# A change to a kernel

A Trainium2 kernel in raw Bass. Each change is traced through the code before it is run; then its result is given, and at the end why.

## The inputs

From the reference program:

~~~python
kernel_name = 'mk_macaron_d1_jaxref_r4_767e16'
_drawn_inputs = setup_inputs
def setup_inputs(seed: int=0):
    np.random.seed(seed)
    _w = jnp.asarray
    def _L0_attn_setup():
        import jax, jax.numpy as jnp
        import numpy as np
        EMBED = 256
        HEADS = 16
        key = jax.random.key(seed)
        ks = jax.random.split(key, 6)
        N, S = (1, 1024)
        half = EMBED // 2
        x = jax.random.normal(ks[0], (N, S, EMBED), dtype=jnp.float32)
        Wq = jax.random.normal(ks[1], (half, half), dtype=jnp.float32) * 0.02
        Wk = jax.random.normal(ks[2], (half, half), dtype=jnp.float32) * 0.02
        Wv = jax.random.normal(ks[3], (half, half), dtype=jnp.float32) * 0.02
        Wo = jax.random.normal(ks[4], (EMBED, half), dtype=jnp.float32) * 0.02
        bo = jnp.zeros((EMBED,), dtype=jnp.float32)
        return {'x': x, 'Wq': Wq, 'Wk': Wk, 'Wv': Wv, 'Wo': Wo, 'bo': bo}
    _L0_attn_in = _L0_attn_setup()
    def _L0_ffn_setup():
        import jax, jax.numpy as jnp
        import numpy as np
        B, N, D = (4, 512, 256)
        SPARSITY = 0.01
        key = jax.random.key(seed)
        k1, k2, k3 = jax.random.split(key, 3)
        x = jax.random.normal(k1, (B, N, D), dtype=jnp.float32)
        spatial = jax.random.normal(k2, (D, D), dtype=jnp.float32) * 0.02
        freq = jnp.fft.fft(spatial, axis=-1)
        k = int(D * SPARSITY)
        mag = jnp.abs(freq)
        kth = jax.lax.top_k(mag, k)[0][:, -1:]
        w_sparse = jnp.where(mag >= kth, freq, 0.0 + 0j)
        bias = jax.random.normal(k3, (D,), dtype=jnp.float32) * 0.01
        return {'x': x, 'w_freq_real': jnp.real(w_sparse).astype(jnp.float32), 'w_freq_imag': jnp.imag(w_sparse).astype(jnp.float32), 'bias': bias}
    _L0_ffn_in = _L0_ffn_setup()
    _d = {'L0_attn_x': _L0_attn_in['x'], 'L0_attn_Wq': _L0_attn_in['Wq'], 'L0_attn_Wk': _L0_attn_in['Wk'], 'L0_attn_Wv': _L0_attn_in['Wv'], 'L0_attn_Wo': _L0_attn_in['Wo'], 'L0_attn_bo': _L0_attn_in['bo'], 'L0_ffn_w_freq_real': _L0_ffn_in['w_freq_real'], 'L0_ffn_w_freq_imag': _L0_ffn_in['w_freq_imag'], 'L0_ffn_bias': _L0_ffn_in['bias']}
    _x0 = _d['L0_attn_x']
    _d['L0_attn_x'] = jax.random.normal(jax.random.fold_in(jax.random.key(seed), 1), (8, 512, 256), dtype=_x0.dtype)
    del _x0
    return _d
def setup_inputs(seed=0):
    import zlib
    import numpy as np
    out = dict(_drawn_inputs(seed))
    spreads = {'L0_attn_bo': (0.0, 0.1)}
    factors = {'L0_attn_Wq': 8.0,
     'L0_attn_Wk': 8.0,
     'L0_attn_Wv': 8.0,
     'L0_attn_Wo': 8.0,
     'L0_ffn_bias': 6.884}
    for name, (base, spread) in spreads.items():
        noise = np.random.default_rng([zlib.crc32(name.encode()), seed]).standard_normal(out[name].shape)
        drawn = base * np.exp(spread * noise) if base else spread * noise
        out[name] = jnp.asarray(drawn.astype(out[name].dtype))
    for name, factor in factors.items():
        out[name] = (out[name] * factor).astype(out[name].dtype)
    return out
~~~

## The kernel

This version passes the check below. Parts that the changes do not touch are left out, as marked.

~~~python
import concourse.bass as bass
from concourse import mybir
from contextlib import ExitStack
import math
F32 = mybir.dt.float32
F32R = mybir.dt.float32r
BF16 = mybir.dt.bfloat16
I32 = mybir.dt.int32
ALU = mybir.AluOpType
ACT = mybir.ActivationFunctionType
AX = mybir.AxisListType
B, S, E = 8, 512, 256
H, Dh = 16, 8
HD = H * Dh
P = 128
T = S // P
C = E // P
PARTS = 2
TERMS = PARTS * PARTS
ROWS = TERMS * Dh
LANES = P // ROWS
SLOTS = H // LANES
ROW_SIGNALS = 16 * 2 * PARTS * LANES
EPS = 1e-5
SCORE_SCALE = 1.0 / float(E // H) ** 0.5
SAFE_SCORE = 60.0
SAFE_PRODUCT = (SAFE_SCORE / SCORE_SCALE) ** 2 / 1.05
NORM_POWER = -0.5
QUADS = 16
PAIRS = 2 * QUADS
PRING = 4
SRING = 3
HALF = E // 2 + 1
COL = 32
DEN = 2 * Dh
LEFT, RIGHT = 0, 1
STEADY = {0: [("V_0", 1, RIGHT), ("F1_0a", 2, LEFT)], 1: [("F1_0", 2, LEFT), ("V_1", 1, RIGHT)],
# ... lines 38 to 43 left out
BEGIN = {0: [("LT", 1, LEFT)], 1: [("KT_0", 1, LEFT)], 2: [("KT_1", 1, LEFT)],
# ... lines 45 to 48 left out
END = {2: [("WO_0", -1, LEFT), ("WO_1", -1, RIGHT)], 3: [("WO_2", -1, LEFT), ("WO_3", -1, RIGHT)],
       9: [("F2_0a", -1, LEFT), ("F2_0", -1, LEFT)], 10: [("F2_1a", -1, LEFT)], 11: [("F2_1", -1, LEFT)],
       12: [("F2_2a", -1, LEFT), ("F2_2", -1, LEFT)], 13: [("F2_3a", -1, LEFT)], 14: [("F2_3", -1, LEFT)]}
GUARD_SLOT = 12
GUARD_STEPS = 4
PROLOGUE, EPILOGUE = -1, B
def slots_of(it):
    if it == PROLOGUE:
        jobs = [(f"F1_{t}", 1) for t in range(T)] + [(name, 1) for name in ("LT", "KT", "QT", "V", "N", "NT")]
        jobs += [(f"F1_{t}", 2) for t in range(T)]
        return {s: [(name, d, LEFT)] for s, (name, d) in enumerate(jobs)}
    if it == EPILOGUE:
        jobs = [[("WO_0", -1, LEFT), ("WO_1", -1, RIGHT)], [("WO_2", -1, LEFT), ("WO_3", -1, RIGHT)]]
        return dict(enumerate(jobs + [[(f"F2_{t}", -1, LEFT)] for t in range(T)]))
    table = BEGIN if it == 0 else END if it == B - 1 else STEADY
    return {s: [(name, d, half) for name, d, half in jobs if it + d < B] for s, jobs in table.items()}
ALL_JOBS = [(it, s, name, it + d, half) for it in range(PROLOGUE, EPILOGUE + 1)
            for s, jobs in sorted(slots_of(it).items()) for name, d, half in jobs]
HALF_OF = {(name, b): half for _, _, name, b, half in ALL_JOBS}
ORDER = [(it, s, name, b) for it, s, name, b, _ in ALL_JOBS if name[-1] != "a"]
INDEX = {(name, b): n for n, (_, _, name, b) in enumerate(ORDER)}
LAST_EARLY = INDEX["NT", 0]
LAST_AHEAD = INDEX["F1_3", 1]
READY = [(name, b) for _, _, name, b, _ in ALL_JOBS if not LAST_EARLY < INDEX[name.rstrip("a"), b] <= LAST_AHEAD]
def evac_count(name, b):
    return INDEX[name, b] + 1
def last_count(kind, b):
    return evac_count(kind if b == 0 else f"{kind}_1", b)
def ready_count(name, b):
    return READY.index((name, b)) + 1
def jobs_at(it, s):
    return [(name, b) for at, slot, name, b, _ in ALL_JOBS if (at, slot) == (it, s)]
def evacuated_at(it, s):
    return [(name, b) for name, b in jobs_at(it, s) if name[-1] != "a"]
def slot_of(name, b):
    return next((it, s) for it, s, other, at, _ in ALL_JOBS if (other, at) == (name, b))
def count_of_slots_to(it, s):
    return len([1 for at, slot, _, _ in ORDER if (at, slot) <= (it, s)])
def quad_units(s):
    g, par, kt = s // 8, (s % 8) // 4, s % 4
    return g, par, kt, [8 * g + 2 * j + par for j in range(LANES)]
def place(h):
    return (h % 8) // 2, 2 * (h // 8) + h % 2
POWERS = [(-math.log(2.0)) ** k / math.factorial(k) for k in range(8)]
SLOT_MM = 3 * LANES
SLOT_TAKEN = 1 + LANES + 1 + 2 * LANES
SLOT_ALONE = 2 * LANES + len(POWERS) + 3
TILE_MM = SLOTS * SLOT_MM + 2
TILE_TAKEN = SLOTS * SLOT_TAKEN + 2
EXACT_MM = T * TILE_MM
EXACT_TAKEN = T * TILE_TAKEN
EXACT_ALONE = T * SLOTS * SLOT_ALONE
WHOLE = float(3 << 22) + 127.0
def build_macaron(nc, x, x_t, wq_t, wk_t, wv_t, wo_rows, bo, w_re, w_im, bias, cos_var, sin_tab, ident_in,
# ... lines 103 to 106 left out
    q_scr = nc.dram_tensor("q_scr", [PARTS, Dh, H, S], F32, kind="Internal").ap()
    k_scr = nc.dram_tensor("k_scr", [H, Dh, PARTS, S], F32, kind="Internal").ap()
    left_scr = nc.dram_tensor("left_scr", [P // 32, 32, HD // 32, T * 32], F32, kind="Internal").ap()
    x2_scr = nc.dram_tensor("x2_scr", [P // 32, 32, E // 32, T * 32], F32, kind="Internal").ap()
    ctx = ExitStack()
    with ctx:
        def sb(name, shape, dt=F32):
            return ctx.enter_context(nc.sbuf_tensor(name, shape, dt))
        def sem(name):
            return ctx.enter_context(nc.semaphore(name))
# ... lines 117 to 139 left out
        x2 = sb("x2", [P, T, E])
# ... lines 141 to 154 left out
        QS = [sb(f"QS{i}", [P, SLOTS, S]) for i in range(2)]
        KS = [sb(f"KS{i}", [P, SLOTS, S]) for i in range(2)]
        VS = [sb(f"VS{i}", [P, T, H, COL]) for i in range(2)]
# ... lines 158 to 179 left out
        scores = [ctx.enter_context(nc.psum_tensor(f"scores{i}", [P, 2, S], F32)) for i in range(SRING)]
        ot = ctx.enter_context(nc.psum_tensor("ot", [P, S], F32))
        misc = ctx.enter_context(nc.psum_tensor("misc", [P, S], F32))
# ... lines 183 to 200 left out
        evacuated = sem("evacuated")
# ... lines 202 to 214 left out
        x2b_done = sem("x2b_done")
# ... lines 216 to 239 left out
        def wait(eng, s, value):
            if value > 0:
                eng.wait_ge(s, value)
        def half_bank(bank):
            return bank[:, 0:C * HALF].rearrange("p (c e) -> p c e", c=C)
        def bank_of(name, b):
            key = name.rstrip("a"), b
            n = INDEX[key]
            if n <= LAST_EARLY:
                return [misc[:, :], ot[:, :], scores[2][:, 0, :], scores[2][:, 1, :]][n % 4]
            if n <= LAST_AHEAD:
                return scores[0][:, (n - LAST_EARLY - 1) // 2, :]
            if b == B - 1 and name[:2] == "WO":
                return [misc[:, :], scores[1][:, 0, :]][int(name[-1]) // 2]
            if b == B - 1 and name[:2] == "F2":
                return [scores[1][:, 1, :], scores[2][:, 0, :], scores[2][:, 1, :], ot[:, :]][int(name[-1])]
            return misc[:, :]
        def half_of(name, b):
            n = INDEX[name.rstrip("a"), b]
            half = (n - LAST_EARLY - 1) % 2 if LAST_EARLY < n <= LAST_AHEAD else HALF_OF[name, b]
            return bank_of(name, b)[:, half * E:(half + 1) * E]
        def store_k(eng):
            eng.dma_start(k_scr.rearrange("h d j s -> (h d) j s"), kp[:, :, :]).then_inc(k_stored, 16)
        def store_q(eng):
            eng.dma_start(q_scr.rearrange("i d h s -> (d h) i s"), qp[:, :, :]).then_inc(q_stored, 16)
        def k_rows(eng, par, slots, lane, loaded):
            heads = slice(SLOTS * lane + slots.start, SLOTS * lane + slots.stop)
            for i in range(PARTS):
                first = ROWS * lane + PARTS * Dh * i
                eng.dma_start(KS[par][first:first + PARTS * Dh, slots, :],
                              k_scr[heads].rearrange("h d j s -> (d j) h s")).then_inc(loaded, 16)
        def q_rows(eng, par, slots, lane, loaded):
            heads = slice(SLOTS * lane + slots.start, SLOTS * lane + slots.stop)
            for j in range(PARTS):
                first = ROWS * lane + j
                eng.dma_start(QS[par][first:ROWS * (lane + 1):PARTS, slots, :],
                              q_scr[:, :, heads, :].rearrange("i d h s -> (i d) h s")).then_inc(loaded, 16)
        @block.sync
        def _(sp):
            def load_x(b):
                wait(sp, evacuated, evac_count("F1_3", b - 2) if b >= 2 else 0)
                sp.dma_start(x_in[b % 2][:, :, :].rearrange("p t e -> p (t e)"), x_v[b]).then_inc(x_loaded[b % 2], 16)
                sp.dma_start(xT_in[b % 2][:, :, :], xt_v[b]).then_inc(xt_loaded[b % 2], 16)
            def first_rows():
                sp.wait_ge(evacuated, last_count("KT", 0))
                store_k(sp)
                sp.wait_ge(k_stored, 16)
                for lane in range(2):
                    k_rows(sp, 0, slice(0, 1), lane, first_rows_in)
                sp.wait_ge(q_stored, 16)
                for lane in range(2):
                    q_rows(sp, 0, slice(0, 1), lane, first_rows_in)
                for lane in range(2):
                    k_rows(sp, 0, slice(1, SLOTS), lane, second_rows_in)
                for lane in range(LANES):
                    q_rows(sp, 0, slice(1, SLOTS), lane, second_rows_in)
            def k_out(b):
                sp.wait_ge(evacuated, last_count("KT", b))
                if b == 1:
                    for loaded in (first_rows_in, second_rows_in):
                        sp.wait_ge(loaded, ROW_SIGNALS)
                wait(sp, rows_loaded, ROW_SIGNALS * (b - 1))
                store_k(sp)
            def k_in(b):
                wait(sp, quad_done, QUADS * (b - 1))
                sp.wait_ge(k_stored, 16 * (b + 1))
                for lane in range(LANES):
                    k_rows(sp, b % 2, slice(0, SLOTS), lane, rows_loaded)
            def q_out(b):
                sp.wait_ge(evacuated, last_count("QT", b))
                store_q(sp)
            def q_in(b, lanes):
                sp.wait_ge(q_stored, 16 * (b + 1))
                for lane in lanes:
                    q_rows(sp, b % 2, slice(0, SLOTS), lane, rows_loaded)
            def x2_through(b):
                sp.wait_ge(x2_turned, b + 1)
                wait(sp, xT_loaded, 16 * b)
                sp.dma_start(x2_scr.rearrange("g f k s -> (g f) (k s)"),
                             x2_blocks[:, :, :, :].rearrange("p k t s -> p (k t s)")).then_inc(x2_stored, 16)
            def xT_in_from(b):
                wait(sp, evacuated, evac_count("F2_3", b - 1) if b else 0)
                sp.wait_ge(x2_stored, 16 * (b + 1))
                sp.dma_start(xT[:, :, :, :, :].rearrange("p c g t s -> p c g (t s)"),
                             x2_scr.rearrange("g f (k c) s -> (f k) c g s", c=C)).then_inc(xT_loaded, 16)
            def left_through(b):
                sp.wait_ge(left_turned, b - 1)
                wait(sp, left_loaded, 16 * (b - 2))
                sp.dma_start(left_scr.rearrange("g f k s -> (g f) (k s)"),
                             left_blocks[:, :, :, :].rearrange("p k t s -> p (k t s)")).then_inc(left_stored, 16)
            def leftT_in(b):
                for kind in ("V", "QT"):
                    sp.wait_ge(evacuated, last_count(kind, b - 1))
                sp.wait_ge(left_stored, 16 * (b - 1))
                sp.dma_start(leftT[:, :].rearrange("p (g s) -> p g s", g=P // 32),
                             left_scr.rearrange("g f k s -> (f k) g s")).then_inc(left_loaded, 16)
            def store_out(b, i):
                sp.wait_ge(evacuated, evac_count(f"F2_{2 * i + 1}", b))
                sp.dma_start(out_v[b][:, 2 * i * E:2 * (i + 1) * E],
                             x_out[:, 2 * i:2 * i + 2, :].rearrange("p t e -> p (t e)")).then_inc(out_stored, 16)
            def store_last_out(b):
                for t in range(T):
                    sp.wait_ge(evacuated, evac_count(f"F2_{t}", b))
                    sp.dma_start(out_v[b][:, t * E:(t + 1) * E], x_out[:, t, :]).then_inc(out_stored, 16)
            sp.dma_start(wre_sb[:, :, :], w_re.rearrange("(c p) e -> p c e", p=P)).then_inc(re_loaded, 16)
            sp.dma_start(wim_sb[:, :, :], w_im.rearrange("(c p) e -> p c e", p=P)).then_inc(im_loaded, 16)
            load_x(0)
            sp.dma_start(x_in[1][:, :, :].rearrange("p t e -> p (t e)"), x_v[1]).then_inc(x_loaded[1], 16)
            sp.dma_start(ident[:, :], ident_in).then_inc(ident_loaded, 16)
            sp.dma_start(wk_sb[:, :], wk_t).then_inc(small_loaded, 16)
            sp.dma_start(wq_sb[:, :], wq_t).then_inc(small_loaded, 16)
            sp.dma_start(head_ones[:, :], head_ones_in).then_inc(small_loaded, 16)
            sp.dma_start(wv_sb[:, :], wv_t).then_inc(small_loaded, 16)
            sp.dma_start(xT_in[1][:, :, :], xt_v[1]).then_inc(xt_loaded[1], 16)
            sp.dma_start(bo_sb[:, :], bo.partition_broadcast(P)).then_inc(late_loaded, 16)
            sp.dma_start(wo_sb[:, :], wo_rows).then_inc(late_loaded, 16)
            load_x(2)
            first_rows()
            for it in range(B):
                if it == 0:
                    k_out(1)
                if it + 1 < B:
                    k_in(it + 1)
                if it >= 1:
                    x2_through(it - 1)
                    xT_in_from(it - 1)
                if it >= 1 and it + 3 < B:
                    load_x(it + 3)
                if it + 1 < B:
                    q_out(it + 1)
                if it == 0:
                    load_x(3)
                if it + 2 < B:
                    left_through(it + 2)
                if it + 1 < B:
                    q_in(it + 1, range(0, 2))
                if it + 2 < B:
                    leftT_in(it + 2)
                if it + 1 < B:
                    q_in(it + 1, range(2, LANES))
                if it >= 1:
                    store_out(it - 1, 0)
                if it + 2 < B:
                    k_out(it + 2)
                if it >= 1:
                    store_out(it - 1, 1)
            store_last_out(B - 1)
            sp.wait_ge(out_stored, 32 * (B - 1) + 16 * T)
        @block.gpsimd
        def _(pool):
            nc.gpsimd.memset(power[:, :], NORM_POWER).then_inc(consts_set, 1)
            for i in range(2):
                nc.gpsimd.memset(VS[i][:, :, :, :], 0.0).then_inc(consts_set, 1)
            nc.gpsimd.memset(v_slot[:, :, :, Dh:2 * Dh], 1.0).then_inc(v_ones, 1)
            pool.wait_ge(consts_set, 3)
            for i in range(2):
                for par in range(2):
                    nc.gpsimd.memset(VS[i][:, :, par::2, DEN + Dh * par:DEN + Dh * (par + 1)], 1.0).then_inc(consts_set, 1)
            def rstd_of(k, count, tiles=slice(0, T)):
                to = rstd[k][(count - 1) % len(rstd[k])]
                pool.wait_ge(mv_done[k], count)
                nc.gpsimd.tensor_scalar(veps[k][:, tiles], mv[k][:, tiles, 1], EPS, None, ALU.add).then_inc(veps_done[k], 1)
                pool.wait_ge(veps_done[k], count)
                nc.gpsimd.tensor_tensor(to[:, tiles], veps[k][:, tiles], power[:, tiles], ALU.pow).then_inc(rstd_done[k], 1)
            def add_row(dst, src, row, done, tiles=slice(0, T)):
                nc.gpsimd.tensor_tensor(dst[:, tiles, :], src[:, tiles, :],
                                        row[:, :].unsqueeze(1).to_broadcast([P, tiles.stop - tiles.start, E]),
                                        ALU.add).then_inc(done, 1)
            def square(parts, sq, step, b):
                pool.wait_ge(step, 2 * (b + 1))
                nc.gpsimd.tensor_tensor(sq[:, :], parts[:, 0, :], parts[:, 0, :], ALU.mult).then_inc(sq_done, 1)
            def add_rows(dst, src, row, done):
                nc.gpsimd.tensor_tensor(dst[:, 0:2, :], src[:, 0:2, :], row[:, :].unsqueeze(1).to_broadcast([P, 2, E]), ALU.add)
                add_row(dst, src, row, done, slice(2, T))
            def end_of(b):
                wait(pool, out_stored, 32 * b)
                add_rows(x_out, x2, half_bias, x2b_done)
            def begin_x2(b):
                pool.wait_ge(evacuated, evac_count("F1_3", b))
                pool.wait_ge(guarded, b + 1)
                if b >= 1:
                    pool.wait_ge(x2_turned, b)
                    pool.wait_ge(x2b_done, b)
                add_rows(x2, x1[b % 3], bo_sb, x2_begun)
            def next_x(b):
                rstd_of(0, b + 1)
                add_rows(x_in[b % 2], x_in[b % 2], half_bias, xb_done)
            pool.wait_ge(bias_set, 1)
            pool.wait_ge(x_loaded[0], 16)
            add_row(x1[0], x_in[0], half_bias, early_biased, slice(0, 2))
            rstd_of(0, 1)
            add_row(x1[0], x_in[0], half_bias, xb_done, slice(2, T))
            pool.wait_ge(x_loaded[1], 16)
            add_rows(x1[1], x_in[1], half_bias, xb_done)
            rstd_of(1, 1)
            rstd_of(0, 2)
            square(kp, sq_k, kp_step, 0)
            square(qp, sq_q, qp_step, 0)
            rstd_of(1, 2)
            pool.wait_ge(late_loaded, 32)
            begin_x2(0)
            next_x(2)
            square(kp, sq_k, kp_step, 1)
            square(qp, sq_q, qp_step, 1)
            rstd_of(1, 3)
            next_x(3)
            square(kp, sq_k, kp_step, 2)
            for it in range(1, B):
                rstd_of(2, it)
                if it + 2 < B:
                    rstd_of(1, it + 3)
                end_of(it - 1)
                if it + 1 < B:
                    square(qp, sq_q, qp_step, it + 1)
                begin_x2(it)
                if it + 3 < B:
                    next_x(it + 3)
                if it + 2 < B:
                    square(kp, sq_k, kp_step, it + 2)
            pool.wait_ge(out_stored, 32 * (B - 1))
            for i in range(2):
                pool.wait_ge(evacuated, evac_count(f"WO_{2 * i + 1}", B - 1))
                add_row(x_out, x2, half_bias, x2b_done, slice(2 * i, 2 * i + 2))
                rstd_of(2, B + i, slice(2 * i, 2 * i + 2))
        @block.scalar
        def _(act):
            act.dma_start(cos_var_sb[:, :, :], cos_var.rearrange("(c p) e -> p c e", p=P)).then_inc(re_loaded, 16)
            act.dma_start(sin_sb[:, :, :], sin_tab.rearrange("(c p) e -> p c e", p=P)).then_inc(im_loaded, 16)
            act.dma_start(bias_raw[:, :], bias.partition_broadcast(P)).then_inc(bias_loaded, 16)
            act.wait_ge(waking_set, 1)
            nc.scalar.activation(probs[0][:, 0, 0:32], waking[:, 0:32], ACT.Exp, scale=SCORE_SCALE)
            for piece, bank, copy in ((1, scores[0][:, 0], even[0]), (3, scores[1][:, 0], even[1])):
                act.wait_ge(ffn_mm, piece)
                nc.scalar.copy(copy[:, :, :], half_bank(bank)).then_inc(ffn_copied, 1)
            act.wait_ge(bias_loaded, 16)
            nc.scalar.mul(half_bias[:, :], bias_raw[:, :], 0.5).then_inc(bias_set, 1)
            for piece, bank, copy in ((5, scores[0][:, 0], even[2]), (6, scores[0][:, 1], odd)):
                act.wait_ge(ffn_mm, piece)
                nc.scalar.mul(copy[:, :, :], half_bank(bank), 0.5 / E).then_inc(ffn_copied, 1)
            act.wait_ge(misc_ready, ready_count("QT", 0))
            nc.scalar.copy(qp[:, 0, :].bitcast(F32R), bank_of("QT", 0)).then_inc(qp_step, 2)
            act.wait_ge(evacuated, evac_count("QT", 0))
            store_q(act)
            act.wait_ge(k_stored, 16)
            for lane in range(2, LANES):
                k_rows(act, 0, slice(0, 1), lane, first_rows_in)
            act.wait_ge(q_stored, 16)
            for lane in range(2, LANES):
                q_rows(act, 0, slice(0, 1), lane, first_rows_in)
            for lane in range(2, LANES):
                k_rows(act, 0, slice(1, SLOTS), lane, second_rows_in)
            for u in range(PAIRS * B):
                act.wait_ge(scores_ready, u // 2 + 1)
                wait(act, quad_done, (u - PRING) // 2 + 1)
                nc.scalar.activation(probs[u % PRING][:, :, :], scores[u % SRING][:, :, :], ACT.Exp,
                                     scale=SCORE_SCALE).then_inc(exp_done, 1)
            for i in range(2):
                act.wait_ge(lastT_ready, i + 1)
                nc.scalar.copy(xT[:, :, :, 2 * i:2 * i + 2, :].rearrange("p c g t s -> p (c g) (t s)"),
                               scores[0][:, i, :].rearrange("p (k s) -> p k s", s=2 * 32)).then_inc(lastT_copied, 1)
        @block.tensor
        def _(pe):
            mm = nc.tensor.matmul
            def spectral(bank, lhsT, rhs, step=1):
                for m in range(C):
                    cols = slice(m, None, C) if step == C else slice(m * P, (m + 1) * P)
                    for c in range(C):
                        last = mm(bank[:, m * HALF:(m + 1) * HALF], lhsT[:, c, cols], rhs[:, c, :],
                                  start=c == 0, stop=c == C - 1)
                last.then_inc(ffn_mm, 1)
            def keep_awake(n, bank=scores[1][:, 1, :]):
                for _ in range(n):
                    mm(bank, waking[:, 0:P], waking[:, :], start=True, stop=True)
            pe.wait_ge(waking_set, 1)
            keep_awake(9)
            pe.wait_ge(re_loaded, 32)
            spectral(scores[0][:, 0], wre_sb, cos_var_sb)
            pe.wait_ge(im_loaded, 32)
            spectral(scores[0][:, 1], wim_sb, sin_sb)
            spectral(scores[1][:, 0], wim_sb, cos_var_sb)
            spectral(scores[1][:, 1], wre_sb, sin_sb)
            def transpose_x2(bank, i):
                into = bank.rearrange("p (c g t s) -> p c g t s", c=C, t=2, s=32)
                for t in range(2):
                    for c in range(C):
                        last = nc.tensor.transpose(into[:, c, :, t, :], x2[:, 2 * i + t, c::C], ident[:, :])
                return last
            def by_columns(dst, terms, parts=None):
                for c in range(len(terms)) if parts is None else parts:
                    weights, rhs = terms[c]
                    for j in range(P // COL):
                        last = mm(dst[COL * j:COL * (j + 1), :], weights(j), rhs, start=c == 0, stop=c == len(terms) - 1)
                return last
            def columns_of(ap, first=0):
                return lambda j: ap[:, first + COL * j:first + COL * (j + 1)]
            def job(name, b):
                n, half = INDEX[name.rstrip("a"), b], half_of(name, b)
                bank = bank_of(name, b)
                if n <= LAST_EARLY:
                    wait(pe, evacuated, n - 3)
                elif n > LAST_AHEAD and not (b == B - 1 and name[:2] in ("WO", "F2")):
                    it, s = slot_of(name, b)
                    pe.wait_ge(evacuated, count_of_slots_to(it, s - 1))
                parts = None
                if name[0] == "F" and (name.rstrip("a") + "a", b) in HALF_OF:
                    parts = [0] if name[-1] == "a" else [1]
                kind, i = name[:2], int(name.rstrip("a")[-1]) if "_" in name else 0
                if kind == "F1":
                    pe.wait_ge(xt_loaded[b % 2], 16 * (b // 2 + 1))
                    last = by_columns(half, [(columns_of(xT_in[b % 2][:, c, :], i * P), half_ffn[:, c, :])
                                             for c in range(C)], parts)
                elif kind == "F2":
                    if b == B - 1:
                        pe.wait_ge(lastT_copied, i // 2 + 1)
                    else:
                        pe.wait_ge(xT_loaded, 16 * (b + 1))
                    last = by_columns(half, [(lambda j, c=c: xT[:, c, j, i, :], half_ffn[:, c, :]) for c in range(C)], parts)
                elif kind == "WO":
                    wait(pe, otn_ready, b + 1)
                    tokens = otn[:, :].rearrange("p (g t s) -> p g t s", g=P // 32, t=T)
                    last = by_columns(half, [(lambda j: tokens[:, j, i, :], wo_sb[:, :])])
                elif name == "LT":
                    wait(pe, normed, b + 1)
                    for t in range(T):
                        last = nc.tensor.transpose(bank[:, t * P:(t + 1) * P], lh[:, t, :], ident[:, :])
                elif kind in ("QT", "KT"):
                    if b < 2:
                        pe.wait_ge(evacuated, evac_count("LT", b))
                    else:
                        pe.wait_ge(left_loaded, 16 * (b - 1))
                    weights = wq_sb if kind == "QT" else wk_sb
                    if b == 0:
                        last = by_columns(bank[:, :], [(columns_of(weights), leftT[:, :])])
                    else:
                        last = by_columns(half, [(columns_of(weights), leftT[:, i * E:(i + 1) * E])])
                elif name == "V":
                    for t in range(T):
                        last = by_columns(bank[:, t * HD:(t + 1) * HD], [(columns_of(leftT, t * P), wv_sb[:, :])])
                elif kind == "V_":
                    for t in range(2):
                        last = by_columns(half[:, t * HD:(t + 1) * HD], [(columns_of(leftT, (2 * i + t) * P), wv_sb[:, :])])
                elif name == "N":
                    pe.wait_ge(sq_done, 2 * (b + 1))
                    for j in range(4):
                        tokens = slice((j % 2) * E, (j % 2 + 1) * E)
                        last = mm(half[COL * j:COL * (j + 1), :], head_ones[:, 1 - j // 2, :],
                                  (sq_k if j // 2 else sq_q)[:, tokens], start=True, stop=True)
                elif name == "NT":
                    pe.wait_ge(evacuated, evac_count("N", b))
                    last = mm(half[0:1, 0:P], norms[:, :], ident[:, :], start=True, stop=True)
                if LAST_EARLY < n <= LAST_AHEAD:
                    last.then_inc(ahead_ready, 1)
                else:
                    last.then_inc(misc_ready, 1)
            def score_quad(b, s):
# ... lines 595 to 607 left out
            def value_quad(b, s):
                g, p, kt, heads = quad_units(s)
                u = PAIRS * b + 2 * s
                if s == 0:
                    pe.wait_ge(evacuated, last_count("V", b))
                if s % 8 == 0:
                    wait(pe, ot_taken, 2 * b + g)
                pe.wait_ge(exp_done, u + 2)
                for j, h in enumerate(heads):
                    last = mm(ot[COL * j:COL * (j + 1), :], VS[b % 2][:, kt, h, :],
                              probs[(u + j // 2) % PRING][:, j % 2, :], start=s % 8 == 0, stop=s % 8 == 7)
                last.then_inc(quad_done, 1)
# ... lines 620 to 653 left out
            def run_jobs(it, s):
                for name, b in jobs_at(it, s):
                    job(name, b)
# ... lines 657 to 676 left out
            keep_awake(8)
            guard(0, evac_count("NT", 0))
            keep_awake(20)
            pe.wait_ge(consts_set, 7)
# ... lines 681 to 695 left out
            def last_transposes(i):
                pe.wait_ge(evacuated, evac_count(f"WO_{2 * i + 1}", B - 1))
                transpose_x2(scores[0][:, i, :], i).then_inc(lastT_ready, 1)
            for t in range(T):
                job(f"WO_{t}", B - 1)
            for i in range(2):
                last_transposes(i)
# ... lines 703 to 705 left out
        def _(dve):
            def norm_stats(k, src, t, last):
                ins = nc.vector.bn_stats(stats[k][:, t, :], src[:, t, :])
                if last:
                    ins.then_inc(stats_done[k], 1)
            def norm_moments(k, count, tiles=range(T)):
                dve.wait_ge(stats_done[k], count)
                for t in tiles:
                    last = nc.vector.bn_aggr(mv[k][:, t, :], stats[k][:, t, :])
                last.then_inc(mv_done[k], 1)
            def norm0_stats(b, tiles=range(T)):
                dve.wait_ge(x_loaded[b % 2], 16 * (b // 2 + 1))
                for t in tiles:
                    norm_stats(0, x_in[b % 2], t, t == T - 1)
            def left_half(b, tiles=range(T)):
                dve.wait_ge(rstd_done[1], b + 1)
                for t in tiles:
                    last = nc.vector.tensor_scalar(lh[:, t, :], x1[b % 3][:, t, 0:HD], mv[1][:, t, 0:1],
                                                   rstd[1][0][:, t:t + 1], ALU.subtract, ALU.mult)
                if tiles[-1] == T - 1:
                    last.then_inc(normed, 1)
            def turn_left(b):
                dve.wait_ge(normed, b + 1)
                wait(dve, left_stored, 16 * (b - 2))
                nc.vector.transpose(left_blocks[:, :, :, :].rearrange("p k t s -> p k (t s)"),
                                    lh[:, :, :].rearrange("p t (f k) -> p k t f", k=HD // 32)).then_inc(left_turned, 1)
            def turn_x2(b, i):
                dve.wait_ge(evacuated, evac_count(f"WO_{2 * i + 1}", b))
                wait(dve, x2_stored, 16 * b)
                last = nc.vector.transpose(x2_blocks[:, :, 2 * i:2 * i + 2, :],
                                           x2[:, 2 * i:2 * i + 2, :].rearrange("p t (f k) -> p k t f", k=E // 32))
                if i:
                    last.then_inc(x2_turned, 1)
            def split(bank, parts, step, stored, b, half=None):
                wait(dve, sq_done, 2 * b)
                wait(dve, stored, 16 * b)
                cols = slice(0, S) if half is None else slice(half * E, (half + 1) * E)
                if half is not None or parts is kp:
                    nc.vector.tensor_copy(parts[:, 0, cols].bitcast(F32R), bank).then_inc(step, 2 if half is None else 1)
                dve.wait_ge(step, 2 * b + (2 if half is None else half + 1))
                nc.vector.tensor_tensor(parts[:, 1, cols].bitcast(F32R), bank, parts[:, 0, cols],
                                        ALU.subtract).then_inc(evacuated, 1)
            def take_x1(tile, b, i):
                dve.wait_ge(rstd_done[0], b + 1)
                wait(dve, x2_begun, b - 2)
                biased = x1[b] if b < 2 else x_in[b % 2]
                return nc.vector.scalar_tensor_tensor(x1[b % 3][:, i, :], tile, rstd[0][b % 2][:, i:i + 1], biased[:, i, :],
                                                      ALU.mult, ALU.add)
# ... lines 754 to 802 left out
            def take_values(b, g):
                dve.wait_ge(quad_done, QUADS * b + 8 * (g + 1))
                wait(dve, ot_step, 4 * b + 2 * g)
                nc.vector.transpose(ot_t[:, :, :].rearrange("p c r -> p (c r)"), ot[:, :]).then_inc(ot_taken, 1)
            def normalize(b, g):
                dve.wait_ge(ot_taken, 2 * b + g + 1)
                nc.vector.reciprocal(recip[:, :, :], ot_t[:, :, DEN::Dh]).then_inc(ot_step, 1)
                dve.wait_ge(ot_step, 4 * b + 2 * g + 1)
                wait(dve, otn_ready, b)
                nc.vector.tensor_tensor(on[:, :, DEN * g:DEN * (g + 1)].rearrange("p c (r d) -> p c r d", d=Dh),
                                        ot_t[:, :, 0:DEN].rearrange("p c (r d) -> p c r d", d=Dh),
                                        recip[:, :, :].unsqueeze(3).to_broadcast([P, S // 32, 2, Dh]),
                                        ALU.mult).then_inc(ot_step, 1)
                if g == 1:
                    dve.wait_ge(ot_step, 4 * b + 4)
                    nc.vector.transpose(otn[:, :], on[:, :, :].rearrange("p c r -> p (c r)")).then_inc(otn_ready, 1)
            def exponentials(alone):
                n = 0
                def step(ins):
                    nonlocal n
                    ins.then_inc(exact_step, 1)
                    n += 1
                    dve.wait_ge(exact_step, alone + n)
                step(nc.vector.tensor_scalar(below[:, :, :], below[:, :, :], SCORE_SCALE / math.log(2.0), -126.0,
                                             ALU.mult, ALU.max))
                step(nc.vector.tensor_scalar(whole[:, :, :], below[:, :, :], WHOLE, None, ALU.add))
                step(nc.vector.scalar_tensor_tensor(below[:, :, :], whole[:, :, :], WHOLE, below[:, :, :],
                                                    ALU.subtract, ALU.subtract))
                step(nc.vector.tensor_scalar(whole[:, :, :].bitcast(I32), whole[:, :, :].bitcast(I32), 23, None,
                                             ALU.logical_shift_left))
                step(nc.vector.tensor_scalar(exact[:, :, :], below[:, :, :], POWERS[-1], None, ALU.mult))
                for c in POWERS[-2:0:-1]:
                    step(nc.vector.scalar_tensor_tensor(exact[:, :, :], exact[:, :, :], c, below[:, :, :], ALU.add, ALU.mult))
                nc.vector.scalar_tensor_tensor(exact[:, :, :], exact[:, :, :], POWERS[0], whole[:, :, :], ALU.add,
                                               ALU.mult).then_inc(exact_taken, 1)
            def guard(b):
                dve.wait_ge(guard_step, GUARD_STEPS * (b + 1))
                small = dve.value_load(safe[0:1, 0:1], min_val=0, max_val=1)
                with dve.If(small == 0):
                    if b == 0:
                        for loaded in (first_rows_in, second_rows_in):
                            dve.wait_ge(loaded, ROW_SIGNALS)
                    else:
                        dve.wait_ge(rows_loaded, ROW_SIGNALS * b)
                    queries = QS[b % 2][:, :, :].rearrange("p h (g t s) -> p h g t s", g=P // 32, t=T)
                    heads = VS[b % 2][:, :, :, :].rearrange("p t (g j r) c -> p t g j r c", g=2, j=LANES, r=2)
                    with dve.Fori(0, T) as t:
                        with dve.Fori(0, 2) as g:
                            with dve.Fori(0, 2) as r:
                                slot = g * 2 + r
                                ready = EXACT_MM * b + t * TILE_MM + slot * SLOT_MM
                                done = EXACT_TAKEN * b + t * TILE_TAKEN + slot * SLOT_TAKEN
                                alone = EXACT_ALONE * b + t * (SLOTS * SLOT_ALONE) + slot * SLOT_ALONE
                                nc.vector.tensor_copy(q_tile[:, :].rearrange("p (g s) -> p g s", s=32).bitcast(F32R),
                                                      queries[:, bass.ds(slot, 1), :, bass.ds(t, 1), :].rearrange("p o g a s -> p (o g a) s").bitcast(F32R))
                                nc.vector.tensor_copy(k_slot[:, :].bitcast(F32R),
                                                      KS[b % 2][:, bass.ds(slot, 1), :].rearrange("p o s -> p (o s)").bitcast(F32R))
                                for kt in range(T):
                                    last = nc.vector.tensor_copy(
                                        v_slot[:, kt, :, 0:Dh],
                                        heads[:, kt, bass.ds(g, 1), :, bass.ds(r, 1), bass.ds(r * Dh, Dh)].rearrange("p a j b d -> p (a j b) d"))
                                last.then_inc(exact_taken, 1)
                                for j in range(LANES):
                                    dve.wait_ge(exact_ready, ready + 1 + j)
                                    nc.vector.tensor_reduce(top[:, :], misc[:, :], AX.X, ALU.max).then_inc(exact_step, 1)
                                    dve.wait_ge(exact_step, alone + 1 + j)
                                    nc.vector.tensor_scalar(below[:, j, :], misc[:, :], top[:, 0:1], None,
                                                            ALU.subtract).then_inc(exact_taken, 1)
                                dve.wait_ge(exact_taken, done + 1 + LANES)
                                exponentials(alone + LANES)
                                for j in range(LANES):
                                    dve.wait_ge(exact_ready, ready + 1 + LANES + 2 * j)
                                    nc.vector.tensor_copy(exactT[:, :], misc[:, :]).then_inc(exact_taken, 1)
                                    dve.wait_ge(exact_ready, ready + 2 + LANES + 2 * j)
                                    nc.vector.reciprocal(share[:, :], misc[:, Dh:2 * Dh]).then_inc(exact_step, 1)
                                    dve.wait_ge(exact_step, alone + LANES + len(POWERS) + 3 + 1 + j)
                                    nc.vector.tensor_tensor(attn[:, bass.ds(slot * Dh + COL * j, Dh)], misc[:, 0:Dh], share[:, :],
                                                            ALU.mult).then_inc(exact_taken, 1)
                        ready = EXACT_MM * b + t * TILE_MM + SLOTS * SLOT_MM
                        dve.wait_ge(exact_ready, ready + 1)
                        nc.vector.tensor_copy(attnT[:, :], misc[:, 0:P]).then_inc(exact_taken, 1)
                        dve.wait_ge(exact_ready, ready + 2)
                        row = x1[b % 3][:, bass.ds(t, 1), :].rearrange("p o e -> p (o e)")
                        nc.vector.tensor_tensor(row, misc[:, 0:E], row, ALU.add).then_inc(exact_taken, 1)
                    nc.vector.memset(QS[b % 2][:, :, :].bitcast(I32), 0)
                    for r in range(2):
                        last = nc.vector.memset(VS[b % 2][:, :, r::2, Dh * r:Dh * (r + 1)].bitcast(I32), 0)
                    last.then_inc(guarded, 1)
                with dve.Else():
                    dve.sem_inc(exact_step, EXACT_ALONE)
                    dve.sem_inc(exact_taken, EXACT_TAKEN)
                    dve.sem_inc(guarded, 1)
            def run_jobs(it, s):
                for name, b in evacuated_at(it, s):
                    evacuate(name, b)
                for name, b in evacuated_at(it, s):
                    kind, i = name[:2], int(name[-1]) if "_" in name else 0
                    if kind == "F1":
                        for t in ([i - 1] if i else []) + ([i] if i == T - 1 else []):
                            dve.wait_ge(evacuated, evac_count(f"F1_{t}", b))
                            norm_stats(1, x1[b % 3], t, t == T - 1)
                        if i == T - 1:
                            norm_moments(1, b + 1)
                    elif kind == "WO" and i % 2:
                        turn_x2(b, i // 2)
            def last_jobs():
                b = B - 1
                for i in range(2):
                    tiles = range(2 * i, 2 * i + 2)
                    for t in tiles:
                        evacuate(f"WO_{t}", b)
                    dve.wait_ge(evacuated, evac_count(f"WO_{2 * i + 1}", b))
                    for t in tiles:
                        norm_stats(2, x2, t, t == tiles[-1])
                    norm_moments(2, b + 1 + i, tiles)
                for t in range(T):
                    evacuate(f"F2_{t}", b)
            def fold(dst, cosines, sines, low, high, pieces, copies):
                dve.wait_ge(ffn_mm, pieces)
                dve.wait_ge(ffn_copied, copies)
                nc.vector.tensor_tensor(dst[:, :, 0:HALF], cosines[:, :, :], sines, low).then_inc(ffn_summed, 1)
                nc.vector.tensor_tensor(dst[:, :, HALF:E], cosines[:, :, HALF - 2:0:-1], sines[:, :, HALF - 2:0:-1],
                                        high).then_inc(ffn_summed, 1)
            nc.vector.memset(waking[:, :].bitcast(I32), 0).then_inc(waking_set, 1)
            fold(are_t, even[0], half_bank(scores[0][:, 1]), ALU.add, ALU.subtract, 2, 1)
            norm0_stats(0, range(0, 2))
            dve.wait_ge(ffn_mm, 3)
            nc.vector.memset(cos_var_sb[0:1, 0, :], 1.0).then_inc(row0_set, 1)
            fold(aim_t, even[1], half_bank(scores[1][:, 1]), ALU.subtract, ALU.add, 4, 2)
            norm0_stats(0, range(2, T))
            norm_moments(0, 1)
            fold(half_ffn, even[2], odd[:, :, :], ALU.subtract, ALU.add, 6, 4)
            for s in range(T):
                run_jobs(PROLOGUE, s)
            norm0_stats(1)
            left_half(0)
            norm_moments(0, 2)
            for s in range(T, T + 6):
                run_jobs(PROLOGUE, s)
            guard(0)
            for s in range(T + 6, 2 * T + 6):
                run_jobs(PROLOGUE, s)
            left_half(1)
            for it in range(B):
                for s in range(QUADS):
                    run_jobs(it, s)
                    if s == 7:
                        take_values(it, 0)
                    if s == 15:
                        take_values(it, 1)
                    if s == 14:
                        normalize(it, 0)
                    if s == 0 and it >= 1:
                        normalize(it - 1, 1)
                    if it >= 1:
                        if s == 4:
                            for t in range(2):
                                norm_stats(2, x2, t, False)
                        if s == 5:
                            for t in range(2, T):
                                norm_stats(2, x2, t, t == T - 1)
                            norm_moments(2, it)
                    else:
                        if s == 0:
                            norm0_stats(2, range(0, 2))
                        if s == 1:
                            norm0_stats(2, range(2, T))
                            norm_moments(0, 3)
                    if it + 2 < B:
                        if s == 8:
                            left_half(it + 2, range(0, 2 if it else T))
                        if s == 9 and it:
                            left_half(it + 2, range(2, T))
                        if s == (9 if it else 8):
                            turn_left(it + 2)
                    if it + 3 < B:
                        if s == 11:
                            norm0_stats(it + 3, range(0, 2))
                        if s == 13:
                            norm0_stats(it + 3, range(2, T))
                            norm_moments(0, it + 4)
                    if s == GUARD_SLOT and it + 1 < B:
                        guard(it + 1)
            normalize(B - 1, 1)
            last_jobs()
def kernel(L0_attn_x, L0_attn_Wq, L0_attn_Wk, L0_attn_Wv, L0_attn_Wo, L0_attn_bo,
           L0_ffn_w_freq_real, L0_ffn_w_freq_imag, L0_ffn_bias):
    import numpy as np
    import concourse.bacc as bacc
    from concourse.bass_utils import run_bass_kernel_spmd
    wo_rows = np.zeros((P, E), np.float32)
    wo = np.asarray(L0_attn_Wo)
    for h in range(H):
        g, j, par = h // 8, (h % 8) // 2, h % 2
        r = COL * j + DEN * g + Dh * par
        wo_rows[r:r + Dh, :] = wo[:, h * Dh:(h + 1) * Dh].T
    angle = 2.0 * np.pi * (np.outer(np.arange(E), np.arange(HALF)) % E) / E
    heads = np.empty(H, np.int64)
    for h in range(H):
        lane, slot = place(h)
        heads[SLOTS * lane + slot] = h
    by_head = (heads[:, None] * Dh + np.arange(Dh)[None, :]).ravel()
    by_dim = (heads[None, :] * Dh + np.arange(Dh)[:, None]).ravel()
    head_ones = np.zeros((P, 2, 32), np.float32)
    head_ones[np.arange(P), 0, np.arange(P) // Dh] = 1.0
    head_ones[np.arange(P), 1, np.arange(P) % H] = 1.0
    x_t = np.asarray(L0_attn_x).reshape(B, P, T, E).transpose(0, 3, 2, 1).reshape(B, E, S)
    cos_var = np.cos(angle).astype(np.float32)
    cos_var[0] = 0.0
    import ml_dtypes
    arrays = {
        "x": np.ascontiguousarray(L0_attn_x),
        "x_t": np.ascontiguousarray(x_t),
        "wq_t": np.ascontiguousarray(np.asarray(L0_attn_Wq)[by_dim].T),
        "wk_t": np.ascontiguousarray(np.asarray(L0_attn_Wk)[by_head].T),
        "wv_t": np.ascontiguousarray(np.asarray(L0_attn_Wv).T),
        "wo_rows": wo_rows,
        "bo": np.ascontiguousarray(L0_attn_bo),
        "w_re": np.ascontiguousarray(L0_ffn_w_freq_real),
        "w_im": np.ascontiguousarray(L0_ffn_w_freq_imag),
        "bias": np.ascontiguousarray(L0_ffn_bias),
        "cos_var": cos_var,
        "sin_tab": np.sin(angle).astype(np.float32),
        "ident_in": np.eye(P, dtype=np.float32),
        "head_ones_in": head_ones.astype(ml_dtypes.bfloat16),
    }
    nc = bacc.Bacc("TRN2", target_bir_lowering=False, num_devices=1)
    args = [nc.dram_tensor(n, a.shape, mybir.dt.from_np(a.dtype), kind="ExternalInput").ap()
            for n, a in arrays.items()]
    out = nc.dram_tensor("out", (B, S, E), F32, kind="ExternalOutput").ap()
    build_macaron(nc, *args, out)
    r = run_bass_kernel_spmd(nc, [arrays], core_ids=[0])
    return r.results[0]["out"]
~~~

## The check

Each version is built for the chip and then run in the instruction-level simulator with its race detector on. The run must end, and the outputs must be finite and agree with the reference within bounds. A version can fail by a data race, a semaphore race, a deadlock, NaN or inf, wrong values, a read of memory that it has not written, or a refusal by the build. The simulator fills memory that was never written with NaN and refuses most reads of bytes that still belong to an earlier tile. The race detector takes semaphore waits and drains, with what follows from them, as order. Queue order serves between TensorE's matmuls and transposes, except in the row-tile case below; on another engine it does not order a compute instruction's write after an earlier compute instruction's read, whatever the distance. It also counts as data races, when nothing orders them, two engines on one PSUM bank and 32-partition quadrant, reads included; two matmuls from different row tiles of one tiling mode into one bank and quadrant; and two Pool instructions in which different Q7 cores both read or both write the same 16 partitions, the cores being counted from each operand's start partition. A wait on an engine's compute instruction covers its earlier compute instructions. Most reads of SBUF or PSUM bytes last written under another tensor's name are refused, padding included.

## Change 1, to the kernel above

~~~diff
--- before.py
+++ after.py
@@ -412,6 +412,7 @@
                 nc.gpsimd.tensor_tensor(dst[:, 0:2, :], src[:, 0:2, :], row[:, :].unsqueeze(1).to_broadcast([P, 2, E]), ALU.add)
                 add_row(dst, src, row, done, slice(2, T))
             def end_of(b):
+                pool.wait_ge(evacuated, evac_count(f"WO_{T - 1}", b))
                 wait(pool, out_stored, 32 * b)
                 add_rows(x_out, x2, half_bias, x2b_done)
             def begin_x2(b):
@@ -445,13 +446,13 @@
             next_x(3)
             square(kp, sq_k, kp_step, 2)
             for it in range(1, B):
+                end_of(it - 1)
+                begin_x2(it)
                 rstd_of(2, it)
                 if it + 2 < B:
                     rstd_of(1, it + 3)
-                end_of(it - 1)
                 if it + 1 < B:
                     square(qp, sq_q, qp_step, it + 1)
-                begin_x2(it)
                 if it + 3 < B:
                     next_x(it + 3)
                 if it + 2 < B:
@@ -950,7 +951,7 @@
                         take_values(it, 0)
                     if s == 15:
                         take_values(it, 1)
-                    if s == 14:
+                    if s == 12:
                         normalize(it, 0)
                     if s == 0 and it >= 1:
                         normalize(it - 1, 1)
~~~

### Trace

1. The diff, hunk by hunk.
 - Hunk 1: `end_of(b)` gains `pool.wait_ge(evacuated, evac_count(f"WO_{T - 1}", b))` ahead of its read of `x2` and write of `x_out`.
 - Hunk 2: in the Pool loop `end_of(it - 1)` and `begin_x2(it)` move ahead of `rstd_of(2, it)`, `rstd_of(1, it + 3)` and `square(qp, ...)`. Touched: `x2`, `x_out`, `x2b_done`, `x2_begun`, `mv_done[2]`, `rstd_done`, `sq_done`.
 - Hunk 3: DVE's `normalize(it, 0)` moves from slot 14 to slot 12. Touched: `ot_t`, `recip`, `on`, `ot_step`.

2. Hunk 1: does the Pool read of `x2` in `end_of` follow its writers? The old order passed through `rstd_of(2, it)`, whose `pool.wait_ge(mv_done[k], count)` lay behind the statistics of `x2`. The new wait names WO_3 of batch b, T = 4. Evacuations share one in-order count, and `job` and `evacuated_at` use the same order, so WO_0 to WO_3 of b are covered. The body of `evacuate` is left out; as `turn_x2` reads `x2` after the same kind of wait, the sum is in `x2` by then. The read is ordered by the new line.

3. The write of `x_out` in `end_of(b)`: `wait(pool, out_stored, 32 * b)`. Each earlier batch stores twice, 16 each. For b = 0 nothing is needed, b = 1 needs 32, and b = 6 needs 192, all from batches 0 to b-1. Those stores themselves waited on the F2 evacuations. This closes.

4. Hunk 2, the write of `x2` by `begin_x2(it)`. Who still reads the old `x2` (batch it-1) in iteration it?
 - Pool: `end_of(it - 1)`, closed by `pool.wait_ge(x2b_done, b)`.
 - DVE: `turn_x2(it-1, 0)` and `(it-1, 1)`, closed by `pool.wait_ge(x2_turned, b)`.
 - DVE: `norm_stats(2, x2, t, False)` for t = 0, 1 at s = 4 and `norm_stats(2, x2, t, t == T - 1)` for t = 2, 3 at s = 5.
 The last group signals `stats_done[2]`, then `norm_moments(2, it)` signals `mv_done[2]`. Before the change, Pool's `rstd_of(2, it)` waited `mv_done[2] >= it` ahead of `begin_x2(it)`. That wait now follows the write.

5. Can another wait of `begin_x2` cover the statistics? Take it = 1, b = 1.
 - `evacuated >= evac_count("F1_3", 1)`: this is `LAST_AHEAD`, from the prologue.
 - `guarded >= 2`: `guard(1)` ran in iteration 0 at slot 12.
 - `x2_turned >= 1`: signalled by `turn_x2(0, 1)`, inside `run_jobs(1, s)` for the slot holding WO_3.
 - `x2b_done >= 1`: Pool's own, after `evacuated` for WO_3 of batch 0.
 The slot table is partly left out. Still, tiles 2 and 3 are read at s = 5 after WO_3 is evacuated, and `run_jobs(it, s)` with its turn precedes the statistics of the same slot. So the turn is issued before the `bn_stats` of tiles 2 and 3, and a wait on it covers only earlier DVE instructions. Were WO_3 placed later than slot 5, the statistics would be later still relative to nothing that Pool waits on.

6. Middle trip, it = 4: Pool needs `evacuated` for WO_3 of batch 3, `out_stored >= 96`, `x2_turned >= 4`, `guarded >= 5`, the last met in iteration 3. None is incremented at or after `norm_stats(2, x2, 3, True)` of iteration 4. Could `evacuated` for F1_3 of batch 4 serve? F1 carries distance 2 in `STEADY`, so it is from iteration 2. Last trip, it = 7: the same with 7 and 8. Pool's `add_rows(x2, x1[b % 3], bo_sb, x2_begun)` writes `x2[:, 2:4, :]` while DVE may still read it: a write after a read on two engines with no semaphore path. The engines are independent processors, by the Trainium skill's architecture page, so program placement gives nothing.

7. Deadlock from the reorder? Pool now waits for WO_3 and the turn before `rstd_of(1, it + 3)`. DVE needs `rstd_done[1]` only in `left_half(it + 2)` at s = 8 and 9, and the WO statistics are at 4 and 5. The turn waits on `x2_stored` of the previous batch, which SP issued in the iteration before. `square(qp, ..., it + 1)` feeds N, which the guard at slot 12 needs, behind nothing later. No cycle shows in the printed lines.

8. Hunk 3: `normalize(it, 0)` at s = 12 waits `ot_taken >= 2*it + 1`, signalled at s = 7 by `take_values(it, 0)`. It waits `otn_ready >= it`, from `normalize(it - 1, 1)` at s = 0. `take_values(it, 1)` at s = 15 waits `ot_step >= 4*it + 2`, so `ot_t` is safe. The guard follows in slot 12 and its printed body touches none of `recip`, `on`, `ot_t`. The move is harmless.

9. Weighing: the moved `normalize` and new evacuation wait hold. The fault is `begin_x2(it)` overwriting `x2` without the `mv_done[2]` order against DVE's `bn_stats`, first in iteration 1. Whether values also go wrong depends on timing, but the missing order exists on every schedule. The forecast is a reported data race on `x2`.

Verdict before the run: it fails with a data race (chance of passing: 4 in 100).

### Result

The version failed with a data race.

~~~text
RaceCondition: Single-core race (core 0)
WRITE(x2) without proper synchronization with prior op READ(x2) which is DVE instruction #145, but this WRITE is only synchronized with DVE instructions through #142.
Prior Instruction I-6039 : DVE BNStats out=[dt.float32@stats2_set:[[24, 128], [1, 6]]] in=[dt.float32@x2_set:[[1024, 128], [1, 256]]] 
Current Instruction I-472 :  PL TensorTensor wait:S[x2b_done]>=1 out=[dt.float32@x2_set:[[1024, 128], [1, 512]]] in=[dt.float32@x1_1_set:[[1024, 128], [1, 512]], dt.float32@bo_sb_set:[[256, 128], [0, 2], [1, 256]]] op=AluOpType.add 
~~~

## Trying a fix

Steps 4 to 6 found this fault. Current I-472, waiting `x2b_done` >= 1, is `begin_x2(1)`'s first Pool add; prior I-6039, DVE #145, is a `bn_stats` of `x2`. The write's order stops at DVE #142. The repair puts `mv_done[2]` >= b before it.

~~~diff
--- before.py
+++ after.py
@@ -422,4 +422,5 @@
                     pool.wait_ge(x2_turned, b)
                     pool.wait_ge(x2b_done, b)
+                    pool.wait_ge(mv_done[2], b)
                 add_rows(x2, x1[b % 3], bo_sb, x2_begun)
             def next_x(b):
~~~

`norm_moments(2, it)` signals after waiting for all four statistics, so the new wait orders every `bn_stats` read before the `x2` write. The reordered calls stay. A deadlock is unlikely: the kernel before the change already held Pool at the same `mv_done[2]` >= it at the head of the trip, while DVE reached slot 5. For it = 7 the count is 7, which is supplied. The remaining risk is an order hidden in left-out lines. Chance of passing: 92 in 100.

The patched version passed the check.

The run confirms that `pool.wait_ge(mv_done[2], b)` ahead of the `x2` write clears the race, and that Pool waiting there causes no deadlock in the simulator; the patched version was not run on a chip. The patch cures the fault. It gives up the overlap of the overwrite with the statistics, and so also holds the add of tiles 0 and 1 until the statistics of tiles 2 and 3; it keeps the new call order. No second printed place needs the same mend, since `begin_x2` alone starts `x2` anew.

## Why change 1 failed

The rule that decides the case is in the text of the check: a write on one engine after another engine's read is ordered only by semaphore waits and drains, with what follows from them. The Trainium skill's architecture page also calls unsynchronised access by independent engines a real hazard. A chip could take statistics of half-overwritten `x2`, so harm is possible there (not run). Before the change, `pool.wait_ge(mv_done[k], count)` inside `rstd_of(2, it)` stood ahead of the write and protected it.

The trace in hindsight. The forecast was right, for the right cause, and steps 4 to 6 decided it. Step 6 spoke only of `x2[:, 2:4, :]`. The printed write carries the `x2b_done` wait, so it is likely the first half, tiles 0 and 1, which would put the last turn of WO_3 no later than the slot 4 statistics. Step 5 left that slot open, because the slot table is partly left out. Its last sentence is false: with WO_3 later than slot 5, the turn would come after the statistics on DVE, and the `x2_turned` wait would cover them. Step 6's iteration for F1_3 and step 2's account of `evacuate` also rest on left-out lines. The patched version keeps the new `end_of` wait, the reordered calls and slot 12 for `normalize`, so the closures in steps 2, 7 and 8 are borne out in the simulator.

To carry over. When a call is moved past another on one engine's queue, list every wait inside it, such as `mv_done` in `rstd_of`. Check whether each access it used to precede has another wait covering the other engine's last conflicting access.
